# A change to a kernel

A Trainium2 kernel in raw Bass. Each change is traced through the code before it is run; then its result is given, and at the end why.

## The inputs

From the reference program:

~~~python
kernel_name = 'mk_adj_resnorm_d2_adj_r2_1b96e1'
~~~

The reference program's inputs, by name, type and shape:

~~~text
x: float32 [16, 512, 256]
adj: float32 [16, 512, 512]
nodemask: bool [16, 512]
L0_gnn_W_qkv: float32 [256, 1536]
L0_gnn_W_out: float32 [512, 256]
L0_gnn_b_out: float32 [256]
L1_gnn_Wv: float32 [256, 256]
L1_gnn_bv: float32 [256]
L1_gnn_aw: float32 [512, 1]
L1_gnn_ab: float32 [1]
L1_gnn_Wk: float32 [3, 256, 256]
L1_gnn_bk: float32 [3, 256]
~~~

## The kernel

This version passes the check below. Parts that the changes do not touch are left out, as marked.

~~~python
from contextlib import ExitStack
import concourse.bass as bass
from concourse import mybir
P = 128
F32 = mybir.dt.float32
F32R = mybir.dt.float32r
BF16 = mybir.dt.bfloat16
U8 = mybir.dt.uint8
ALU = mybir.AluOpType
ACT = mybir.ActivationFunctionType
HEADS = 8
DH = 64
GAIN = 0.33
SCORE_SCALE = DH ** -0.5
SLOPE = 0.2
EPS_NORM = 1e-5
EPS_SUM = 1e-12
MASKED = 1e30
LOWEST = -3.0e38
LAYER0_JOBS = [
    (-3, "x_transpose", 0), (-3, "x_transpose", 1), (-2, "query", 0), (-2, "key", 0),
    (0, "value", 0), (1, "value", 1), (2, "value", 2), (3, "value", 3),
    (5, "query", 1), (6, "key", 1), (13, "query", 2), (14, "key", 2), (21, "query", 3), (22, "key", 3),
    (26, "mixed_value", 0), (27, "mixed_value", 1),
    (28, "adj_transpose", 0), (29, "adj_transpose", 1), (30, "adj_transpose", 2), (31, "adj_transpose", 3),
    (34, "adj_product", 0), (35, "adj_product", 1), (35, "adj_product", 2), (35, "adj_product", 3),
    (37, "out_product", 0), (37, "out_product", 1)]
LAYER1_JOBS = [
    (3, "x1_transpose", 0), (4, "x1_transpose", 1),
    (7, "hop0", 0), (7, "hop0", 1), (8, "hop0", 2), (8, "hop0", 3), (9, "source_score", 0),
    (10, "hop12", 0), (11, "hop12", 1), (12, "hop12", 2), (15, "hop12", 3),
    (17, "diffuse2", 0), (18, "diffuse2", 1), (19, "diffuse2", 2), (20, "diffuse2", 3),
    (23, "diffuse1", 0), (24, "diffuse1", 1), (25, "diffuse1", 2), (25, "diffuse1", 3)]
LAYER0_SIDE = [(30, "edge_split", 0), (31, "edge_split", 1), (32, "edge_split", 2), (33, "edge_split", 3),
               (29, "head_split", 0), (29, "head_split", 1), (33, "head_split", 2), (36, "head_split", 3)]
LAYER1_SIDE = [(0, "moments0", 0), (1, "normalize0", 0),
               (10, "edge_score", 0), (10, "edge_score", 1), (11, "alpha_exp", 0), (11, "alpha_exp", 1),
               (12, "alpha_split", 0), (12, "alpha_split", 1), (12, "edge_score", 2), (12, "edge_score", 3),
               (13, "alpha_exp", 2), (13, "alpha_exp", 3), (14, "alpha_split", 2), (14, "alpha_split", 3),
               (21, "hop1_split", 0), (22, "hop1_split", 1), (27, "moments1", 0), (28, "normalize1", 0)]
SPLITS = ("x_transpose", "query", "key", "value", "mixed_value", "x1_transpose", "hop12",
          "edge_split", "head_split", "alpha_split", "hop1_split")
RING = 3
SLOTS = range(-3, 38)
UNITS_END = 32
class Plan:
    def __init__(self, layer0, layer1, offset):
        jobs = (LAYER0_JOBS if layer0 else []) + (LAYER1_JOBS if layer1 else [])
        side = (LAYER0_SIDE if layer0 else []) + (LAYER1_SIDE if layer1 else [])
        self.jobs = sorted(jobs, key=lambda j: j[0])
        self.layer0, self.layer1 = layer0, layer1
        self.slots = {slot: [j[1:] for j in self.jobs if j[0] == slot] for slot in SLOTS}
        self.side = {slot: [j[1:] for j in side if j[0] == slot] for slot in SLOTS}
        self.order = {j[1:]: n for n, j in enumerate(self.jobs)}
        self.bank = {j[1:]: (n + offset) % RING for n, j in enumerate(self.jobs)}
        self.taken = {slot: [] for slot in SLOTS}
        for slot, *j in self.jobs:
            self.taken[slot + 1 if 0 <= slot < UNITS_END else slot].append(tuple(j))
        split = [j for slot in SLOTS for j in self.side[slot] + self.taken[slot] if j[0] in SPLITS]
        self.split = {j: n for n, j in enumerate(split)}
FULL = Plan(True, True, 0)
FIRST = Plan(True, False, (-len(LAYER0_JOBS)) % RING)
LAST = Plan(False, True, 0)
assert len(FULL.jobs) % RING == 0
class Signal:
    def __init__(self, sem, first, full):
        self.sem, self.first, self.full = sem, first, full
    def total(self, step, count, unit=1):
        if isinstance(step, int):
            return ((0 if step == 0 else self.first + (step - 1) * self.full) + count) * unit
        assert self.first + count > 0, "a wait on a register must be on a value above zero"
        return step * (self.full * unit) + (self.first - self.full + count) * unit
    def wait(self, eng, step, count, unit=1):
        value = self.total(step, count, unit)
        if not isinstance(value, int) or value > 0:
            eng.wait_ge(self.sem, value)
def graph_layers(nc, x, adj, nodemask, w_qkv, w_out, b_out, w_v, b_v, att_w, att_b, w_k, b_k, out):
    B, N, D = x.shape
    NT = N // P
    KT = D // P
    HD = HEADS * DH
    HT = HD // P
    PAIRS = HEADS // 2
    UNITS = HEADS * NT
    HOPS = w_k.shape[0]
    BUFS = 3
    assert UNITS == UNITS_END and NT == 4 and KT == 2 and HT == 4 and HOPS == 3 and N == 512
    ctx = ExitStack()
    with ctx:
        def sb(name, shape, dt=F32):
            return ctx.enter_context(nc.sbuf_tensor(name, shape, dt))
        def sem(name):
            return ctx.enter_context(nc.semaphore(name))
        def every(name, count):
            return Signal(sem(name), count, count)
        def layer1_only(name, count):
            return Signal(sem(name), 0, count)
        x_in = sb("x_in", [P, NT, D])
        adj_in = sb("adj_in", [P, NT, N])
        mask_in = sb("mask_in", [P, N], U8)
        mix = sb("mix", [P, NT, D])
        x_hi, x_lo = sb("x_hi", [P, KT, N], F32R), sb("x_lo", [P, KT, N], F32R)
        q_hi, q_lo = sb("q_hi", [P, 2, N], F32R), sb("q_lo", [P, 2, N], F32R)
        k_hi, k_lo = sb("k_hi", [P, 2, N], F32R), sb("k_lo", [P, 2, N], F32R)
        value = sb("value", [P, NT, HEADS, 2, DH], F32R)
# ... lines 106 to 116 left out
        heads = sb("heads", [P, HT, N])
        adj_t = sb("adj_t", [P, NT, N])
        edge_hi, edge_lo = sb("edge_hi", [P, NT, N], F32R), sb("edge_lo", [P, NT, N], F32R)
        edge = sb("edge", [P, 2, N])
        x1 = sb("x1", [P, NT, D])
        x1_hi, x1_lo = sb("x1_hi", [P, KT, N], F32R), sb("x1_lo", [P, KT, N], F32R)
        y = sb("y", [P, NT, D])
        hop1 = sb("hop1", [P, NT, D])
        hop_hi, hop_lo = sb("hop_hi", [P, NT, D + 2], F32R), sb("hop_lo", [P, NT, D + 2], F32R)
# ... lines 126 to 146 left out
        def flat(t):
            return t[:, :, :].rearrange("p a b -> p (a b)")
# ... lines 149 to 170 left out
        bank = [ctx.enter_context(nc.psum_tensor(f"job_bank{i}", [P, 512], F32)) for i in range(RING)]
        score_bank = [ctx.enter_context(nc.psum_tensor(f"score_bank{i}", [P, 512], F32)) for i in range(2)]
        turned_bank = [ctx.enter_context(nc.psum_tensor(f"turned_bank{i}", [P, 512], F32)) for i in range(2)]
        out_bank = ctx.enter_context(nc.psum_tensor("out_bank", [P, 512], F32))
        def parts(name, index):
            slot = index % 2
            rows2 = slice(2 * index, 2 * index + 2)
            heads_at = (q_hi, q_lo) if slot == 0 else (k_hi, k_lo)
            return {
                "x_transpose": lambda: (x_hi[:, slot, :], x_lo[:, slot, :]),
                "x1_transpose": lambda: (x1_hi[:, slot, :], x1_lo[:, slot, :]),
                "query": lambda: (q_hi[:, slot, :], q_lo[:, slot, :]),
                "key": lambda: (k_hi[:, slot, :], k_lo[:, slot, :]),
                "value": lambda: (value[:, index, :, 0, :], value[:, index, :, 1, :]),
                "hop12": lambda: (hop_hi[:, index, 0:D], hop_lo[:, index, 0:D]),
                "hop1_split": lambda: (hop_hi[:, rows2, 0:D], hop_lo[:, rows2, 0:D]),
                "edge_split": lambda: (edge_hi[:, index, :], edge_lo[:, index, :]),
                "alpha_split": lambda: (edge_hi[:, index, :], edge_lo[:, index, :]),
                "head_split": lambda: tuple(t[:, index // 2, :] for t in heads_at),
            }[name]()
        def whole(plan, name, index):
            if name == "hop1_split":
                return hop1[:, 2 * index:2 * index + 2, :]
            if name in ("edge_split", "alpha_split"):
                return edge[:, index % 2, :]
            if name == "head_split":
                return heads[:, index, :]
            b = bank[plan.bank[name, index]]
            if name == "hop12":
                return b[:, D:2 * D]
            if name == "value":
                return b[:, :].rearrange("p (h d) -> p h d", h=HEADS)
            return b[:, :]
        x_loaded = every("x_loaded", 1)
        adj_loaded = every("adj_loaded", 1)
        mask_loaded = every("mask_loaded", 1)
        mask_read = every("mask_read", 1)
        row_masks_written = every("row_masks_written", 1)
        x_bias_written = every("x_bias_written", 1)
        job_done = Signal(sem("job_done"), len(FIRST.jobs), len(FULL.jobs))
        high_written = Signal(sem("high_written"), len(FIRST.split), len(FULL.split))
        split_written = Signal(sem("split_written"), len(FIRST.split), len(FULL.split))
        scores_done = every("scores_done", UNITS)
        max_written = every("max_written", UNITS)
        exp_bias_written = every("exp_bias_written", UNITS)
# ... lines 216 to 241 left out
        moments1 = layer1_only("moments1", 2 * NT + 1)
# ... lines 243 to 254 left out
        setup_dve = sem("setup_dve")
        setup_pe = sem("setup_pe")
        setup_hi = sem("setup_hi")
        def f32(t):
            return t.bitcast(F32)
        def halves(b):
            return b[:, :].rearrange("p (a d) -> p a d", a=2)
        block = ctx.enter_context(nc.Block())
        @block.sync
        def _(sp):
            for t in range(KT):
                sp.dma_start(wqkv_raw[t], w_qkv[t * P:(t + 1) * P, :]).then_inc(wqkv_loaded, 16)
            sp.dma_start(wout[:, :, :], w_out.rearrange("(t p) d -> p t d", p=P)).then_inc(wout_loaded, 16)
            sp.dma_start(wv_raw, w_v.rearrange("(t p) d -> p t d", p=P)).then_inc(wv_loaded, 16)
            for t in range(KT):
                sp.dma_start(wk_raw[:, t, :, :], w_k[:, t * P:(t + 1) * P, :].rearrange("k p d -> p k d")
                             ).then_inc(wk_loaded, 16)
            sp.dma_start(att_cols, att_w.rearrange("(g p) o -> p g o", p=P), allow_slow_non_contiguous=True
                         ).then_inc(small_loaded, 16)
            sp.dma_start(bv_cols, b_v.rearrange("(g p o) -> p g o", p=P, o=1), allow_slow_non_contiguous=True
                         ).then_inc(small_loaded, 16)
            sp.dma_start(att_b_all, att_b.rearrange("(a o) -> a o", a=1).broadcast_to([P, 1])
                         ).then_inc(small_loaded, 16)
            sp.dma_start(b_out_all[:, :], b_out.rearrange("(a d) -> a d", a=1).broadcast_to([P, D])
                         ).then_inc(small_loaded, 16)
            sp.dma_start(bk_raw, b_k.rearrange("(a k) d -> a k d", a=1).broadcast_to([P, HOPS, D])
                         ).then_inc(small_loaded, 16)
            sp.dma_start(mask_rows_u8, nodemask.rearrange("b (t p) -> (b t) p", p=P)
                         ).then_inc(mask_rows_loaded, 16)
            def loaded_once():
                sp.wait_ge(wqkv_loaded, 16 * KT)
            def load_graph(s, plan):
                loaded_once()
                if not isinstance(s, int) or s > 0:
                    last = plan.order["x_transpose", KT - 1] + 1
                    job_done.wait(sp, s - 1, last)
                    x_bias_written.wait(sp, s - 1, 1)
                rows = x[bass.ds(s, 1)].rearrange("b (t p) d -> p (b t) d", p=P)
                sp.dma_start(x_in[:, :, :], rows).then_inc(x_loaded.sem, 16)
                loaded_once()
                if not isinstance(s, int) or s > 0:
                    mask_read.wait(sp, s - 1, 1)
                else:
                    sp.wait_ge(setup_dve, MASK_ROWS_STEP)
                sp.dma_start(mask_in[:, :], nodemask[bass.ds(s, 1)].broadcast_to([P, N])
                             ).then_inc(mask_loaded.sem, 16)
                loaded_once()
                if not isinstance(s, int) or s > 0:
                    job_done.wait(sp, s - 1, plan.order["adj_transpose", NT - 1] + 1)
                else:
                    sp.wait_ge(setup_dve, SETUP_DVE_STEPS)
                sp.dma_start(adj_in[:, :, :], adj[bass.ds(s, 1)].rearrange("b (t p) n -> p (b t) n", p=P)
                             ).then_inc(adj_loaded.sem, 16)
            def store_graph(s, g):
                loaded_once()
                out_written.wait(sp, s, 1)
                sp.dma_start(out[bass.ds(g, 1)].rearrange("b (t p) d -> p (b t) d", p=P), y[:, :, :]
                             ).then_inc(out_stored.sem, 16)
            sp.sem_inc(out_stored.sem, 16)
            load_graph(0, FIRST)
            load_graph(1, FIRST)
            with sp.Fori(2, B) as s:
                load_graph(s, FULL)
                store_graph(s - 1, s - 2)
            store_graph(B - 1, B - 2)
            store_graph(B, B - 1)
            out_stored.wait(sp, B, 1, 16)
        @block.tensor
        def _(pe):
            def split_product(dst, pairs, first=True):
                for n, (a_hi, a_lo, b_hi, b_lo) in enumerate(pairs):
                    nc.tensor.matmul(dst, a_hi, b_hi, start=(n == 0), stop=False)
                    nc.tensor.matmul(dst, a_hi, b_lo, start=False, stop=False)
                    last = nc.tensor.matmul(dst, a_lo, b_hi, start=False, stop=(n == len(pairs) - 1))
                return last
# ... lines 330 to 360 left out
            def bank_read(plan, name, index):
                if name in SPLITS:
                    return split_written, plan.split[name, index] + 1
                return {"adj_transpose": edge_exp_written, "adj_product": adj_part_written,
                        "out_product": mix_written, "hop0": hop0_written, "source_score": edge_score_written,
                        "diffuse2": hop1_written, "diffuse1": hops_summed
                        }[name], NT if name == "source_score" else index + 1
            def begin(plan, s, name, index):
                n = plan.order[name, index] - RING
                if n >= 0:
                    signal, count = bank_read(plan, *plan.jobs[n][1:])
                    signal.wait(pe, s, count)
                elif not isinstance(s, int) or s > 0:
                    signal, count = bank_read(FULL, *LAYER0_JOBS[n][1:])
                    signal.wait(pe, s - 1, count)
                return bank[plan.bank[name, index]]
            def split_ready(plan, s, name, index):
                split_written.wait(pe, s, plan.split[name, index] + 1)
            def tile(index):
                return slice(index * P, (index + 1) * P)
            def job(plan, s, name, index):
                done = job_done.sem
                b = begin(plan, s, name, index)
                if name in ("x_transpose", "x1_transpose", "adj_transpose"):
                    if index == 0:
                        if name == "x_transpose":
                            x_loaded.wait(pe, s, 1, 16)
                        elif name == "adj_transpose":
                            adj_loaded.wait(pe, s, 1, 16)
                        else:
                            x1_written.wait(pe, s, NT)
                    src = {"x_transpose": x_in, "x1_transpose": x1, "adj_transpose": adj_in}[name]
                    for t in range(NT):
# ... lines 394 to 398 left out
                    last = split_product(b[:, :], [(wqkv_hi[:, t, kind, tile(index)], wqkv_lo[:, t, kind, tile(index)],
                                                    x_hi[:, t, :], x_lo[:, t, :]) for t in range(KT)])
                elif name == "value":
                    last = split_product(b[:, :], [(x_hi[:, t, tile(index)], x_lo[:, t, tile(index)],
                                                    wqkv_hi[:, t, 2, :], wqkv_lo[:, t, 2, :]) for t in range(KT)])
                elif name == "mixed_value":
                    for half in range(2):
# ... lines 406 to 415 left out
                elif name == "out_product":
                    if index == 0:
                        split_ready(plan, s, "head_split", HT - 1)
                    for half in range(2):
                        rows = tile(2 * index + half)
                        last = split_product(b[:, half * D:(half + 1) * D],
                                             [tuple(part[:, rows] for part in parts("head_split", t))
                                              + (wout_hi[:, t, :], wout_lo[:, t, :]) for t in range(HT)])
                elif name == "hop0":
                    if index == 0:
# ... lines 426 to 446 left out
            def score(s, plan, u):
                h, i = divmod(u, NT)
                pair, rows = h // 2, slice((h % 2) * DH, (h % 2 + 1) * DH)
                if i == 0 and h % 2 == 0:
                    split_ready(plan, s, "key", pair)
                max_written.wait(pe, s, u - 1)
                split_product(score_bank[u % 2][:, :],
                              [(q_hi[rows, pair % 2, tile(i)], q_lo[rows, pair % 2, tile(i)],
                                k_hi[rows, pair % 2, :], k_lo[rows, pair % 2, :])]).then_inc(scores_done.sem, 1)
            def turn(s, u):
                probs_written.wait(pe, s, u + 1)
# ... lines 458 to 461 left out
            def weigh(s, plan, h, half):
                if h == 0 and half == 0:
                    split_ready(plan, s, "value", NT - 1)
                if half == 0:
                    head_written.wait(pe, s, h)
                turned_split.wait(pe, s, NT * h + 2 * half + 2)
                cols = slice(half * 2 * P, (half + 1) * 2 * P)
                for j in range(NT):
                    both = value[:, j, h, :, :].rearrange("p a d -> p (a d)")
                    nc.tensor.matmul(out_bank[:, cols], both, turned_hi[:, j, cols], start=(j == 0), stop=False)
                    last = nc.tensor.matmul(out_bank[:, cols], both, turned_lo[:, j, cols], start=False,
                                            stop=(j == NT - 1))
                last.then_inc(half_done.sem, 1)
            def step(s, plan):
                for slot in SLOTS:
                    if plan.layer0 and 0 <= slot - 2 < UNITS:
                        turn(s, slot - 2)
                    if plan.layer0 and 0 <= slot < UNITS:
                        score(s, plan, slot)
                    for name, index in plan.slots[slot]:
                        job(plan, s, name, index)
                    h, half = divmod(slot - 5, NT)
                    if plan.layer0 and half % 2 == 0 and 0 <= h < HEADS:
                        weigh(s, plan, h, half // 2)
            step(0, FIRST)
            with pe.Fori(1, B) as s:
                step(s, FULL)
            step(B, LAST)
        @block.scalar
        def _(act):
            for t in range(KT):
                act.wait_ge(wqkv_loaded, 16 * KT)
                cols = wqkv_raw[t].rearrange("p (h i d) -> p i h d", h=HEADS, i=3)
                nc.scalar.activation(wvh[:, t, :].rearrange("p (h d) -> p h d", h=HEADS), cols[:, 2], ACT.Copy
# ... lines 496 to 514 left out
            def split(plan, s, name, index):
                if name in plan_banks:
                    job_done.wait(act, s, plan.order[name, index] + 1)
                elif name == "edge_split":
                    edge_written.wait(act, s, index + 1)
                    if index == 0 and plan.layer1:
                        job_done.wait(act, s, plan.order["diffuse1", NT - 1] + 1)
                elif name == "alpha_split":
                    alpha_written.wait(act, s, index + 1)
                elif name == "hop1_split":
                    hop1_written.wait(act, s, 2 * index + 2)
                    job_done.wait(act, s, plan.order["diffuse2", NT - 1] + 1)
                elif name == "head_split":
                    head_written.wait(act, s, 2 * index + 2)
                    scores_done.wait(act, s, UNITS - 2 * NT if index < 2 else UNITS)
                if name == "mixed_value":
                    b = bank[plan.bank[name, index]]
                    for half in range(2):
                        t = 2 * index + half
                        last = nc.scalar.activation(mixed_hi[:, t, :], b[:, half * D:(half + 1) * D], ACT.Identity,
                                                    scale=row_mask[:, t:t + 1])
                    last.then_inc(high_written.sem, 1)
                    return
                if name == "hop12":
                    nc.scalar.activation(hop1[:, index, :], bank[plan.bank[name, index]][:, 0:D], ACT.Copy)
                high, _ = parts(name, index)
                nc.scalar.activation(high, whole(plan, name, index), ACT.Copy).then_inc(high_written.sem, 1)
            plan_banks = {name for _, name, _ in LAYER0_JOBS + LAYER1_JOBS}
            def job(plan, s, name, index):
                if name in SPLITS:
                    split(plan, s, name, index)
                elif name == "adj_transpose":
                    b = bank[plan.bank[name, index]]
                    job_done.wait(act, s, plan.order[name, index] + 1)
                    nc.scalar.activation(adj_t[:, index, :], b[:, :], ACT.Copy)
                    if index >= 2:
                        split_written.wait(act, s, plan.split["edge_split", index - 2] + 1)
                    nc.scalar.activation(edge[:, index % 2, :], b[:, :], ACT.Exp, scale=-1.0
                                         ).then_inc(edge_exp_written.sem, 1)
                elif name == "edge_score":
                    job_done.wait(act, s, plan.order["source_score", 0] + 1)
                    hop0_written.wait(act, s, NT)
                    if index >= 2:
                        split_written.wait(act, s, plan.split["alpha_split", index - 2] + 1)
                    nc.scalar.activation(edge[:, index % 2, :], bank[plan.bank["source_score", 0]][:, :], ACT.Identity,
                                         bias=target_score[:, index:index + 1]).then_inc(edge_score_written.sem, 1)
                elif name == "alpha_exp":
                    leaky_written.wait(act, s, index + 1)
                    nc.scalar.activation(edge[:, index % 2, :], edge[:, index % 2, :], ACT.Exp
                                         ).then_inc(alpha_exp_written.sem, 1)
            def exponent(s, u):
                i, half = u % NT, probs[:, u % BUFS, :]
                exp_bias_written.wait(act, s, u + 1)
                nc.scalar.activation(half, half, ACT.Exp, bias=exp_bias[:, u % 2:u % 2 + 1],
                                     scale=row_scale[:, i:i + 1], accum_out=row_sum[:, i:i + 1]
                                     ).then_inc(exp_written.sem, 1)
            def turned(ap_of, u):
                return ap_of[:, :, (u % NT) * P:(u % NT + 1) * P]
            def split_turned(s, u):
                probs_turned.wait(act, s, u + 1)
                half_done.wait(act, s, u // 2 - 1)
                nc.scalar.activation(turned(turned_hi, u), turned_bank[u % 2][:, :].rearrange("p (j i) -> p j i", j=NT),
                                     ACT.Copy).then_inc(turned_high.sem, 1)
            def take_head(s, h):
                rows = slice((h % 2) * DH, (h % 2 + 1) * DH)
                half_done.wait(act, s, 2 * h + 2)
                nc.scalar.activation(heads[rows, h // 2, :], out_bank[DH:2 * DH, :], ACT.Copy
                                     ).then_inc(head_low_copied.sem, 1)
            def step(s, plan):
                for slot in SLOTS:
                    if plan.layer0 and slot % NT == 0 and 0 <= slot // NT - 2 < HEADS:
                        take_head(s, slot // NT - 2)
                    for name, index in plan.side[slot] + plan.taken[slot]:
                        job(plan, s, name, index)
                    if plan.layer0 and 0 <= slot - 2 < UNITS:
                        split_turned(s, slot - 2)
                    if plan.layer0 and 0 <= slot < UNITS:
                        exponent(s, slot)
            step(0, FIRST)
            with act.Fori(1, B) as s:
                step(s, FULL)
            step(B, LAST)
        @block.vector
        def _(dve):
            setup = [0]
            def link(instruction):
                setup[0] += 1
                instruction.then_inc(setup_dve, 1)
                dve.wait_ge(setup_dve, setup[0])
# ... lines 604 to 689 left out
            def invert_sum(s, u):
                i = u % NT
                exp_written.wait(dve, s, u + 1)
                nc.vector.reciprocal(row_inv[:, i:i + 1], row_sum[:, i:i + 1]).then_inc(inv_written.sem, 1)
            def split_turned(s, u):
                cols = slice((u % NT) * P, (u % NT + 1) * P)
                turned_high.wait(dve, s, u + 1)
                nc.vector.tensor_tensor(turned_lo[:, :, cols], turned_bank[u % 2][:, :].rearrange("p (j i) -> p j i", j=NT),
                                        f32(turned_hi[:, :, cols]), ALU.subtract).then_inc(turned_split.sem, 1)
            def take_head(s, h):
                rows = slice((h % 2) * DH, (h % 2 + 1) * DH)
                head_low_copied.wait(dve, s, h + 1)
                nc.vector.tensor_tensor(heads[rows, h // 2, :], out_bank[0:DH, :], heads[rows, h // 2, :], ALU.add
                                        ).then_inc(head_written.sem, 1)
# ... lines 704 to 713 left out
            def split(plan, s, name, index):
                high_written.wait(dve, s, plan.split[name, index] + 1)
                if name == "mixed_value":
                    b = bank[plan.bank[name, index]]
                    for half in range(2):
                        t = 2 * index + half
                        last = nc.vector.scalar_tensor_tensor(
                            out=mixed_lo[:, t, :], in0=b[:, half * D:(half + 1) * D], scalar=row_mask[:, t:t + 1],
                            in1=f32(mixed_hi[:, t, :]), op0=ALU.mult, op1=ALU.subtract)
                    last.then_inc(split_written.sem, 1)
                    return
                high, low = parts(name, index)
                nc.vector.tensor_tensor(low, whole(plan, name, index), f32(high), ALU.subtract
                                        ).then_inc(split_written.sem, 1)
# ... lines 728 to 731 left out
            def job(plan, s, name, index):
# ... lines 733 to 745 left out
                                                       rstd1[:, t:t + 1], ALU.subtract, ALU.mult)
                    last.then_inc(out_written.sem, 1)
                elif name == "edge_score":
                    half = edge[:, index % 2, :]
                    edge_score_written.wait(dve, s, index + 1)
                    nc.vector.scalar_tensor_tensor(out=half, in0=half, scalar=SLOPE, in1=half,
                                                   op0=ALU.mult, op1=ALU.max).then_inc(leaky_written.sem, 1)
                elif name == "adj_product":
                    job_done.wait(dve, s, plan.order[name, index] + 1)
                    x_bias_written.wait(dve, s, 1)
                    nc.vector.scalar_tensor_tensor(
# ... lines 757 to 795 left out
            def step(s, plan):
                if plan.layer0:
                    masks(s)
                for slot in SLOTS:
                    if plan.layer0 and 0 <= slot - 3 < UNITS:
                        split_turned(s, slot - 3)
                    if plan.layer0 and 0 <= slot < UNITS:
                        score_max(s, slot)
                    if plan.layer0 and 0 <= slot - 1 < UNITS:
                        invert_sum(s, slot - 1)
                    if plan.layer0 and slot % NT == 0 and 0 <= slot // NT - 2 < HEADS:
                        take_head(s, slot // NT - 2)
                    for name, index in plan.side[slot] + plan.taken[slot]:
                        job(plan, s, name, index)
            step(0, FIRST)
            with dve.Fori(1, B) as s:
                step(s, FULL)
            step(B, LAST)
        @block.gpsimd
        def _(pool):
            nc.gpsimd.memset(ones, 1.0).then_inc(const_written, 1)
            pool.wait_ge(const_written, 1)
            nc.gpsimd.affine_select(out=ident[:, :], in_=ones, compare_op=ALU.is_equal, fill=0.0, base=0,
                                    pattern=[[-1, P]], channel_multiplier=1).then_inc(ident_written, 1)
            pool.wait_ge(small_loaded, 16 * 5)
            pool.wait_ge(setup_dve, SETUP_DVE_STEPS)
            def reciprocal_root(s, moments, rstd, var, signal):
                moments.wait(pool, s, 2 * NT + 1)
                nc.gpsimd.tensor_tensor(rstd[:, :], var[:, :], neg_half[:, :], ALU.pow).then_inc(signal.sem, 1)
            def normalize(s, u):
                i = u % NT
                inv_written.wait(pool, s, u + 1)
                nc.gpsimd.tensor_tensor(probs[:, u % BUFS, :], probs[:, u % BUFS, :],
                                        row_inv[:, i:i + 1].broadcast_to([P, N]), ALU.mult
                                        ).then_inc(probs_written.sem, 1)
            def add_bias(s, plan, t):
                if t == 0:
                    x_loaded.wait(pool, s, 1, 16)
                    if plan.layer1:
                        x1_written.wait(pool, s, NT)
                last = nc.gpsimd.tensor_tensor(mix[:, t, :], x_in[:, t, :], b_out_all[:, :], ALU.add)
                if t == NT - 1:
                    last.then_inc(x_bias_written.sem, 1)
            def step(s, plan):
                for slot in SLOTS:
                    if plan.layer0 and 0 <= slot - 1 < UNITS:
                        normalize(s, slot - 1)
                    if plan.layer0 and 5 <= slot < 5 + NT:
                        add_bias(s, plan, slot - 5)
                    for name, index in plan.side[slot] + plan.taken[slot]:
                        half = edge[:, index % 2, :]
                        if name == "moments0":
                            reciprocal_root(s, moments0, rstd0, var0, rstd0_written)
                        elif name == "moments1":
                            reciprocal_root(s, moments1, rstd1, var1, rstd1_written)
                        elif name == "alpha_exp":
                            alpha_exp_written.wait(pool, s, index + 1)
                            nc.gpsimd.tensor_tensor(half, half, adj_t[:, index, :], ALU.mult
                                                    ).then_inc(alpha_written.sem, 1)
                        elif name == "adj_transpose":
                            edge_exp_written.wait(pool, s, index + 1)
                            nc.gpsimd.tensor_tensor(half, half, adj_t[:, index, :], ALU.add
                                                    ).then_inc(edge_written.sem, 1)
            step(0, FIRST)
            with pool.Fori(1, B) as s:
                step(s, FULL)
            step(B, LAST)
MASK_ROWS_STEP = 1
PROJ_READY_STEP = MASK_ROWS_STEP + 4 + 2 + 1 + 1 + 4 + 1
ATT_PROJ_STEP = PROJ_READY_STEP + 1 + 2 + 2 + 2
SETUP_DVE_STEPS = ATT_PROJ_STEP + 6 + 2 + 8 + 4 + 2 + 3
_INS = ['x', 'adj', 'nodemask', 'L0_gnn_W_qkv', 'L0_gnn_W_out', 'L0_gnn_b_out', 'L1_gnn_Wv', 'L1_gnn_bv',
        'L1_gnn_aw', 'L1_gnn_ab', 'L1_gnn_Wk', 'L1_gnn_bk']
def kernel(**inputs):
# ... lines 870 to 875 left out
    for name in _INS:
        a = _np.ascontiguousarray(inputs[name])
        arrays[f"in_{name}_dram"] = a
        args.append(nc.dram_tensor(f"in_{name}_dram", a.shape, _mybir.dt.from_np(a.dtype), kind="ExternalInput").ap())
    shape = inputs["x"].shape
    args.append(nc.dram_tensor("out_0_dram", shape, _mybir.dt.float32, kind="ExternalOutput").ap())
# ... lines 882 to 885 left out
~~~

## The check

Each version is built for the chip and then run in the instruction-level simulator with its race detector on. The run must end, and the outputs must be finite and agree with the reference within bounds. A version can fail by a data race, a semaphore race, a deadlock, NaN or inf, wrong values, a read of memory that it has not written, or a refusal by the build. The simulator fills memory that was never written with NaN and refuses most reads of bytes that still belong to an earlier tile.

## Change 1, to the kernel above

~~~diff
--- before.py
+++ after.py
@@ -17,35 +17,35 @@
 EPS_SUM = 1e-12
 MASKED = 1e30
 LOWEST = -3.0e38
+NEXT_JOBS = [(30, "x_transpose", 0), (31, "x_transpose", 1), (32, "query", 0), (33, "key", 0)]
 LAYER0_JOBS = [
-    (-3, "x_transpose", 0), (-3, "x_transpose", 1), (-2, "query", 0), (-2, "key", 0),
     (0, "value", 0), (1, "value", 1), (2, "value", 2), (3, "value", 3),
-    (5, "query", 1), (6, "key", 1), (13, "query", 2), (14, "key", 2), (21, "query", 3), (22, "key", 3),
-    (26, "mixed_value", 0), (27, "mixed_value", 1),
-    (28, "adj_transpose", 0), (29, "adj_transpose", 1), (30, "adj_transpose", 2), (31, "adj_transpose", 3),
+    (5, "query", 1), (6, "key", 1), (13, "query", 2), (14, "key", 2), (18, "query", 3), (19, "key", 3),
+    (24, "mixed_value", 0), (25, "mixed_value", 1),
+    (27, "adj_transpose", 0), (28, "adj_transpose", 1), (29, "adj_transpose", 2), (30, "adj_transpose", 3),
     (34, "adj_product", 0), (35, "adj_product", 1), (35, "adj_product", 2), (35, "adj_product", 3),
     (37, "out_product", 0), (37, "out_product", 1)]
 LAYER1_JOBS = [
-    (3, "x1_transpose", 0), (4, "x1_transpose", 1),
-    (7, "hop0", 0), (7, "hop0", 1), (8, "hop0", 2), (8, "hop0", 3), (9, "source_score", 0),
-    (10, "hop12", 0), (11, "hop12", 1), (12, "hop12", 2), (15, "hop12", 3),
-    (17, "diffuse2", 0), (18, "diffuse2", 1), (19, "diffuse2", 2), (20, "diffuse2", 3),
-    (23, "diffuse1", 0), (24, "diffuse1", 1), (25, "diffuse1", 2), (25, "diffuse1", 3)]
+    (4, "x1_transpose", 0), (4, "x1_transpose", 1),
+    (7, "hop0", 0), (8, "hop0", 1), (9, "hop0", 2), (10, "hop0", 3), (11, "source_score", 0),
+    (12, "hop12", 0), (15, "hop12", 1), (16, "hop12", 2), (17, "hop12", 3),
+    (20, "diffuse2", 0), (21, "diffuse2", 1), (22, "diffuse2", 2), (23, "diffuse2", 3),
+    (26, "diffuse1", 0), (27, "diffuse1", 1), (28, "diffuse1", 2), (29, "diffuse1", 3)]
 LAYER0_SIDE = [(30, "edge_split", 0), (31, "edge_split", 1), (32, "edge_split", 2), (33, "edge_split", 3),
-               (29, "head_split", 0), (29, "head_split", 1), (33, "head_split", 2), (36, "head_split", 3)]
+               (26, "head_split", 0), (27, "head_split", 1), (33, "head_split", 2), (36, "head_split", 3)]
 LAYER1_SIDE = [(0, "moments0", 0), (1, "normalize0", 0),
-               (10, "edge_score", 0), (10, "edge_score", 1), (11, "alpha_exp", 0), (11, "alpha_exp", 1),
-               (12, "alpha_split", 0), (12, "alpha_split", 1), (12, "edge_score", 2), (12, "edge_score", 3),
-               (13, "alpha_exp", 2), (13, "alpha_exp", 3), (14, "alpha_split", 2), (14, "alpha_split", 3),
-               (21, "hop1_split", 0), (22, "hop1_split", 1), (27, "moments1", 0), (28, "normalize1", 0)]
+               (12, "edge_score", 0), (12, "edge_score", 1), (13, "edge_score", 2), (13, "edge_score", 3),
+               (13, "alpha_exp", 0), (14, "alpha_exp", 1), (15, "alpha_exp", 2), (16, "alpha_exp", 3),
+               (15, "alpha_split", 0), (16, "alpha_split", 1), (17, "alpha_split", 2), (18, "alpha_split", 3),
+               (25, "hop1_split", 0), (25, "hop1_split", 1), (31, "moments1", 0), (32, "normalize1", 0)]
 SPLITS = ("x_transpose", "query", "key", "value", "mixed_value", "x1_transpose", "hop12",
           "edge_split", "head_split", "alpha_split", "hop1_split")
 RING = 3
-SLOTS = range(-3, 38)
+SLOTS = range(38)
 UNITS_END = 32
 class Plan:
-    def __init__(self, layer0, layer1, offset):
-        jobs = (LAYER0_JOBS if layer0 else []) + (LAYER1_JOBS if layer1 else [])
+    def __init__(self, layer0, layer1, following, offset):
+        jobs = (LAYER0_JOBS if layer0 else []) + (LAYER1_JOBS if layer1 else []) + (NEXT_JOBS if following else [])
         side = (LAYER0_SIDE if layer0 else []) + (LAYER1_SIDE if layer1 else [])
         self.jobs = sorted(jobs, key=lambda j: j[0])
         self.layer0, self.layer1 = layer0, layer1
@@ -55,21 +55,30 @@
         self.bank = {j[1:]: (n + offset) % RING for n, j in enumerate(self.jobs)}
         self.taken = {slot: [] for slot in SLOTS}
         for slot, *j in self.jobs:
-            self.taken[slot + 1 if 0 <= slot < UNITS_END else slot].append(tuple(j))
+            self.taken[slot + 1 if slot < UNITS_END else slot].append(tuple(j))
         split = [j for slot in SLOTS for j in self.side[slot] + self.taken[slot] if j[0] in SPLITS]
         self.split = {j: n for n, j in enumerate(split)}
-FULL = Plan(True, True, 0)
-FIRST = Plan(True, False, (-len(LAYER0_JOBS)) % RING)
-LAST = Plan(False, True, 0)
+FULL = Plan(True, True, True, 0)
 assert len(FULL.jobs) % RING == 0
+FIRST = Plan(True, False, True, -len(LAYER0_JOBS + NEXT_JOBS))
+BEFORE = Plan(False, False, True, -len(LAYER0_JOBS + 2 * NEXT_JOBS))
+FINAL = Plan(True, True, False, 0)
+LAST = Plan(False, True, False, len(FINAL.jobs))
+BEFORE.previous, FIRST.previous, FULL.previous, FINAL.previous, LAST.previous = None, BEFORE, FULL, FULL, FINAL
+assert [j[1:] for j in FIRST.jobs[-RING:]] == [j[1:] for j in FULL.jobs[-RING:]]
+assert not any(j[1] in SPLITS for j in FULL.jobs[-RING:])
 class Signal:
-    def __init__(self, sem, first, full):
-        self.sem, self.first, self.full = sem, first, full
+    def __init__(self, sem, before, first, full, last, final):
+        self.sem, self.before, self.first, self.full, self.last, self.final = sem, before, first, full, last, final
     def total(self, step, count, unit=1):
         if isinstance(step, int):
-            return ((0 if step == 0 else self.first + (step - 1) * self.full) + count) * unit
-        assert self.first + count > 0, "a wait on a register must be on a value above zero"
-        return step * (self.full * unit) + (self.first - self.full + count) * unit
+            start = 0 if step < 0 else self.before
+            start += self.first if step > 0 else 0
+            start += (min(step, self.final) - 1) * self.full if step > 1 else 0
+            start += self.last if step > self.final else 0
+            return (start + count) * unit
+        assert self.before + self.first + count > 0, "a wait on a register must be on a value above zero"
+        return step * (self.full * unit) + (self.before + self.first - self.full + count) * unit
     def wait(self, eng, step, count, unit=1):
         value = self.total(step, count, unit)
         if not isinstance(value, int) or value > 0:
@@ -92,9 +101,11 @@
         def sem(name):
             return ctx.enter_context(nc.semaphore(name))
         def every(name, count):
-            return Signal(sem(name), count, count)
+            return Signal(sem(name), 0, count, count, count, B - 1)
         def layer1_only(name, count):
-            return Signal(sem(name), 0, count)
+            return Signal(sem(name), 0, 0, count, count, B - 1)
+        def planned(name, count):
+            return Signal(sem(name), count(BEFORE), count(FIRST), count(FULL), count(FINAL), B - 1)
         x_in = sb("x_in", [P, NT, D])
         adj_in = sb("adj_in", [P, NT, N])
         mask_in = sb("mask_in", [P, N], U8)
@@ -117,7 +128,7 @@
         heads = sb("heads", [P, HT, N])
         adj_t = sb("adj_t", [P, NT, N])
         edge_hi, edge_lo = sb("edge_hi", [P, NT, N], F32R), sb("edge_lo", [P, NT, N], F32R)
-        edge = sb("edge", [P, 2, N])
+        edge = sb("edge", [P, 3, N])
         x1 = sb("x1", [P, NT, D])
         x1_hi, x1_lo = sb("x1_hi", [P, KT, N], F32R), sb("x1_lo", [P, KT, N], F32R)
         y = sb("y", [P, NT, D])
@@ -172,10 +183,13 @@
         score_bank = [ctx.enter_context(nc.psum_tensor(f"score_bank{i}", [P, 512], F32)) for i in range(2)]
         turned_bank = [ctx.enter_context(nc.psum_tensor(f"turned_bank{i}", [P, 512], F32)) for i in range(2)]
         out_bank = ctx.enter_context(nc.psum_tensor("out_bank", [P, 512], F32))
+        def edge_tile(layer, index):
+            if index < 3:
+                return edge[:, index, :]
+            return heads[:, HT - 1, :] if layer == 1 else edge[:, 0, :]
         def parts(name, index):
             slot = index % 2
             rows2 = slice(2 * index, 2 * index + 2)
-            heads_at = (q_hi, q_lo) if slot == 0 else (k_hi, k_lo)
             return {
                 "x_transpose": lambda: (x_hi[:, slot, :], x_lo[:, slot, :]),
                 "x1_transpose": lambda: (x1_hi[:, slot, :], x1_lo[:, slot, :]),
@@ -186,15 +200,21 @@
                 "hop1_split": lambda: (hop_hi[:, rows2, 0:D], hop_lo[:, rows2, 0:D]),
                 "edge_split": lambda: (edge_hi[:, index, :], edge_lo[:, index, :]),
                 "alpha_split": lambda: (edge_hi[:, index, :], edge_lo[:, index, :]),
-                "head_split": lambda: tuple(t[:, index // 2, :] for t in heads_at),
+                "head_split": lambda: (x1_hi[:, slot, :], x1_lo[:, slot, :]) if index < KT else
+                                      (hop_hi[:, 2 * slot:2 * slot + 2, 0:D], hop_lo[:, 2 * slot:2 * slot + 2, 0:D]),
             }[name]()
+        def head_rows(t, i):
+            if t < KT:
+                return x1_hi[:, t, i * P:(i + 1) * P], x1_lo[:, t, i * P:(i + 1) * P]
+            cols = slice((i % 2) * P, (i % 2 + 1) * P)
+            return tuple(part[:, 2 * (t - KT) + i // 2, cols] for part in (hop_hi, hop_lo))
         def whole(plan, name, index):
             if name == "hop1_split":
                 return hop1[:, 2 * index:2 * index + 2, :]
             if name in ("edge_split", "alpha_split"):
-                return edge[:, index % 2, :]
+                return edge_tile(0 if name == "edge_split" else 1, index)
             if name == "head_split":
-                return heads[:, index, :]
+                return heads[:, index, :] if index < KT else heads[:, index, :].rearrange("p (a d) -> p a d", a=2)
             b = bank[plan.bank[name, index]]
             if name == "hop12":
                 return b[:, D:2 * D]
@@ -207,9 +227,9 @@
         mask_read = every("mask_read", 1)
         row_masks_written = every("row_masks_written", 1)
         x_bias_written = every("x_bias_written", 1)
-        job_done = Signal(sem("job_done"), len(FIRST.jobs), len(FULL.jobs))
-        high_written = Signal(sem("high_written"), len(FIRST.split), len(FULL.split))
-        split_written = Signal(sem("split_written"), len(FIRST.split), len(FULL.split))
+        job_done = planned("job_done", lambda plan: len(plan.jobs))
+        high_written = planned("high_written", lambda plan: len(plan.split))
+        split_written = planned("split_written", lambda plan: len(plan.split))
         scores_done = every("scores_done", UNITS)
         max_written = every("max_written", UNITS)
         exp_bias_written = every("exp_bias_written", UNITS)
@@ -286,8 +306,7 @@
             def load_graph(s, plan):
                 loaded_once()
                 if not isinstance(s, int) or s > 0:
-                    last = plan.order["x_transpose", KT - 1] + 1
-                    job_done.wait(sp, s - 1, last)
+                    job_done.wait(sp, s - 1, 0)
                     x_bias_written.wait(sp, s - 1, 1)
                 rows = x[bass.ds(s, 1)].rearrange("b (t p) d -> p (b t) d", p=P)
                 sp.dma_start(x_in[:, :, :], rows).then_inc(x_loaded.sem, 16)
@@ -370,8 +389,8 @@
                 if n >= 0:
                     signal, count = bank_read(plan, *plan.jobs[n][1:])
                     signal.wait(pe, s, count)
-                elif not isinstance(s, int) or s > 0:
-                    signal, count = bank_read(FULL, *LAYER0_JOBS[n][1:])
+                elif plan.previous and -n <= len(plan.previous.jobs):
+                    signal, count = bank_read(plan.previous, *plan.previous.jobs[n][1:])
                     signal.wait(pe, s - 1, count)
                 return bank[plan.bank[name, index]]
             def split_ready(plan, s, name, index):
@@ -384,7 +403,7 @@
                 if name in ("x_transpose", "x1_transpose", "adj_transpose"):
                     if index == 0:
                         if name == "x_transpose":
-                            x_loaded.wait(pe, s, 1, 16)
+                            x_loaded.wait(pe, s + 1, 1, 16)
                         elif name == "adj_transpose":
                             adj_loaded.wait(pe, s, 1, 16)
                         else:
@@ -399,6 +418,8 @@
                     last = split_product(b[:, :], [(wqkv_hi[:, t, kind, tile(index)], wqkv_lo[:, t, kind, tile(index)],
                                                     x_hi[:, t, :], x_lo[:, t, :]) for t in range(KT)])
                 elif name == "value":
+                    if index == 0:
+                        split_written.wait(pe, s, 0)
                     last = split_product(b[:, :], [(x_hi[:, t, tile(index)], x_lo[:, t, tile(index)],
                                                     wqkv_hi[:, t, 2, :], wqkv_lo[:, t, 2, :]) for t in range(KT)])
                 elif name == "mixed_value":
@@ -417,9 +438,8 @@
                     if index == 0:
                         split_ready(plan, s, "head_split", HT - 1)
                     for half in range(2):
-                        rows = tile(2 * index + half)
                         last = split_product(b[:, half * D:(half + 1) * D],
-                                             [tuple(part[:, rows] for part in parts("head_split", t))
+                                             [head_rows(t, 2 * index + half)
                                               + (wout_hi[:, t, :], wout_lo[:, t, :]) for t in range(HT)])
                 elif name == "hop0":
                     if index == 0:
@@ -447,7 +467,9 @@
             def score(s, plan, u):
                 h, i = divmod(u, NT)
                 pair, rows = h // 2, slice((h % 2) * DH, (h % 2 + 1) * DH)
-                if i == 0 and h % 2 == 0:
+                if u == 0:
+                    split_written.wait(pe, s, 0)
+                elif i == 0 and h % 2 == 0:
                     split_ready(plan, s, "key", pair)
                 max_written.wait(pe, s, u - 1)
                 split_product(score_bank[u % 2][:, :],
@@ -483,9 +505,11 @@
                     h, half = divmod(slot - 5, NT)
                     if plan.layer0 and half % 2 == 0 and 0 <= h < HEADS:
                         weigh(s, plan, h, half // 2)
+            step(-1, BEFORE)
             step(0, FIRST)
-            with pe.Fori(1, B) as s:
+            with pe.Fori(1, B - 1) as s:
                 step(s, FULL)
+            step(B - 1, FINAL)
             step(B, LAST)
         @block.scalar
         def _(act):
@@ -526,7 +550,9 @@
                     job_done.wait(act, s, plan.order["diffuse2", NT - 1] + 1)
                 elif name == "head_split":
                     head_written.wait(act, s, 2 * index + 2)
-                    scores_done.wait(act, s, UNITS - 2 * NT if index < 2 else UNITS)
+                    if plan.layer1:
+                        used = ("hop12", NT - 1) if index < KT else ("diffuse1", NT - 1)
+                        job_done.wait(act, s, plan.order[used] + 1)
                 if name == "mixed_value":
                     b = bank[plan.bank[name, index]]
                     for half in range(2):
@@ -547,20 +573,22 @@
                     b = bank[plan.bank[name, index]]
                     job_done.wait(act, s, plan.order[name, index] + 1)
                     nc.scalar.activation(adj_t[:, index, :], b[:, :], ACT.Copy)
-                    if index >= 2:
-                        split_written.wait(act, s, plan.split["edge_split", index - 2] + 1)
-                    nc.scalar.activation(edge[:, index % 2, :], b[:, :], ACT.Exp, scale=-1.0
+                    if plan.layer1:
+                        split_written.wait(act, s, plan.split["alpha_split", index] + 1)
+                    if index == 3:
+                        split_written.wait(act, s, plan.split["edge_split", 0] + 1)
+                    nc.scalar.activation(edge_tile(0, index), b[:, :], ACT.Exp, scale=-1.0
                                          ).then_inc(edge_exp_written.sem, 1)
                 elif name == "edge_score":
                     job_done.wait(act, s, plan.order["source_score", 0] + 1)
                     hop0_written.wait(act, s, NT)
-                    if index >= 2:
-                        split_written.wait(act, s, plan.split["alpha_split", index - 2] + 1)
-                    nc.scalar.activation(edge[:, index % 2, :], bank[plan.bank["source_score", 0]][:, :], ACT.Identity,
+                    if index == 0:
+                        split_written.wait(act, s, 0)
+                    nc.scalar.activation(edge_tile(1, index), bank[plan.bank["source_score", 0]][:, :], ACT.Identity,
                                          bias=target_score[:, index:index + 1]).then_inc(edge_score_written.sem, 1)
                 elif name == "alpha_exp":
                     leaky_written.wait(act, s, index + 1)
-                    nc.scalar.activation(edge[:, index % 2, :], edge[:, index % 2, :], ACT.Exp
+                    nc.scalar.activation(edge_tile(1, index), edge_tile(1, index), ACT.Exp
                                          ).then_inc(alpha_exp_written.sem, 1)
             def exponent(s, u):
                 i, half = u % NT, probs[:, u % BUFS, :]
@@ -590,9 +618,11 @@
                         split_turned(s, slot - 2)
                     if plan.layer0 and 0 <= slot < UNITS:
                         exponent(s, slot)
+            step(-1, BEFORE)
             step(0, FIRST)
-            with act.Fori(1, B) as s:
+            with act.Fori(1, B - 1) as s:
                 step(s, FULL)
+            step(B - 1, FINAL)
             step(B, LAST)
         @block.vector
         def _(dve):
@@ -746,7 +776,7 @@
                                                        rstd1[:, t:t + 1], ALU.subtract, ALU.mult)
                     last.then_inc(out_written.sem, 1)
                 elif name == "edge_score":
-                    half = edge[:, index % 2, :]
+                    half = edge_tile(1, index)
                     edge_score_written.wait(dve, s, index + 1)
                     nc.vector.scalar_tensor_tensor(out=half, in0=half, scalar=SLOPE, in1=half,
                                                    op0=ALU.mult, op1=ALU.max).then_inc(leaky_written.sem, 1)
@@ -807,9 +837,11 @@
                         take_head(s, slot // NT - 2)
                     for name, index in plan.side[slot] + plan.taken[slot]:
                         job(plan, s, name, index)
+            step(-1, BEFORE)
             step(0, FIRST)
-            with dve.Fori(1, B) as s:
+            with dve.Fori(1, B - 1) as s:
                 step(s, FULL)
+            step(B - 1, FINAL)
             step(B, LAST)
         @block.gpsimd
         def _(pool):
@@ -843,7 +875,7 @@
                     if plan.layer0 and 5 <= slot < 5 + NT:
                         add_bias(s, plan, slot - 5)
                     for name, index in plan.side[slot] + plan.taken[slot]:
-                        half = edge[:, index % 2, :]
+                        half = edge_tile(0 if name == "adj_transpose" else 1, index)
                         if name == "moments0":
                             reciprocal_root(s, moments0, rstd0, var0, rstd0_written)
                         elif name == "moments1":
@@ -856,9 +888,11 @@
                             edge_exp_written.wait(pool, s, index + 1)
                             nc.gpsimd.tensor_tensor(half, half, adj_t[:, index, :], ALU.add
                                                     ).then_inc(edge_written.sem, 1)
+            step(-1, BEFORE)
             step(0, FIRST)
-            with pool.Fori(1, B) as s:
+            with pool.Fori(1, B - 1) as s:
                 step(s, FULL)
+            step(B - 1, FINAL)
             step(B, LAST)
 MASK_ROWS_STEP = 1
 PROJ_READY_STEP = MASK_ROWS_STEP + 4 + 2 + 1 + 1 + 4 + 1
~~~

### Trace

1. The diff, hunk by hunk:
- Job tables: `NEXT_JOBS` puts x_transpose 0/1, query 0 and key 0 of the following graph at slots 30 to 33. Most other slots move, and SLOTS becomes 0..37.
- Plan and Signal: new plans BEFORE and FINAL, a `previous` link, five-part totals, and `planned`.
- `edge` goes from 2 to 3 tiles; `edge_tile(1,3)` is `heads[:,3,:]` and `edge_tile(0,3)` is `edge[:,0,:]`.
- `head_split` writes x1_hi/x1_lo and hop_hi/hop_lo in place of q/k; `head_rows` reads them.
- SP: the x load waits `job_done.wait(sp, s - 1, 0)`.
- PE: `begin` uses `plan.previous`, x_transpose waits `x_loaded` of s+1, and value 0 and score 0 wait `split_written(s, 0)`.
- ACT: waits change in head_split, adj_transpose and edge_score. DVE and Pool use `edge_tile`.
- All engines run step -1 (BEFORE), 0, 1..B-2 (loop), B-1 (FINAL), B (LAST).

2. Counts and banks. LAYER0 has 4+6+2+4+4+2 = 22 jobs, LAYER1 2+4+1+4+4+4 = 19, NEXT 4. FULL is 45 (45%3 = 0, assert holds), FIRST 26, BEFORE 4, FINAL 41. BEFORE offset -30 gives banks 0,1,2,0. FIRST offset -26 begins at 1 and ends at (25-26)%3 = 2. FULL begins at 0. FINAL ends at 40%3 = 1, and LAST with offset 41 begins at 2. The ring is continuous.

3. Does `begin` name the right previous reader? FIRST n=-3..-1 gives BEFORE x_transpose 1, query 0, key 0, awaited at step -1, where `start` is 0. Loop trip s=1 really follows FIRST but uses FULL. The last three are adj_product 3, out_product 0 and out_product 1 in both, and both asserts hold. Their signals are not split counters, so their counts do not depend on the plan. FINAL follows FULL, LAST follows FINAL. Right.

4. Totals. job_done at step 0 starts at 4, step 1 at 30, step 2 at 75. With a register: s*45 + 4+26-45 = 45s-15, which gives 30 at s=1. Step B-1 starts at 30+45(B-2), and step B adds 41. `every` at B gives B times its count; `layer1_only` gives B-1 times. Both match the increments made. The final `out_stored` value with the initial `sem_inc` is unchanged.

5. Loads. BEFORE's x_transpose waits `x_loaded` 16. In step s it waits 16(s+2), graph s+1. Could SP be stuck before that load? Load x(s+1) waits job_done at the start of s (x_transpose of s finished in s-1) and `x_bias_written(s)`, which Pool posts around slot 8, needing x1 from slot 1. Before it in SP order stands the store of step s-1, which depends on step s-1 alone. x_transpose at slot 30 is later than all of these. No cycle. add_bias(s) still finds graph s in x_in because the next load waits for it.

6. Overwriting x and q/k early. x_hi's printed readers are value (slots 0-3) and query/key up to slot 19. ACT's split of x_transpose waits for that job's `job_done`, at slot 30 on PE; the Trainium skill's TensorE page says matmuls complete in program order, so earlier readers are finished. Query 0 at slot 32 writes q slot 0, last read by pair 2, units 16..23. Key 0 likewise. Query 3 at 18 writes q slot 1 after pair 1, units 8..15, and unit 24 waits `key` 3. DVE's low half waits `high_written`, so it inherits the order. Value 0 and score 0 wait the whole previous split total, which includes x_transpose and key 0. Closed.

7. Head_split storage. x1_hi is read by the layer 1 products; head_split 0/1 (slots 26, 27) wait hop12 3. hop_hi is read by diffuse; head_split 2/3 wait diffuse1 3. In FIRST no layer 1 job has run. Shape: `hop_hi[:, 2*slot:2*slot+2, 0:D]` is [P,2,256], against heads rearranged to [P,2,256]. head_rows i=3, t=2 reads row 1, columns 128..255, which is position 384..511. Columns D..D+1 stay untouched. out_product waits head_split 3, the last split in the plan. The next step's x1_transpose and hop12 splits wait jobs that PE runs after out_product.

8. Is heads[:,3] safe as edge tile 3? In step s edge_score 3 (slot 13) writes it; edge_score 0 first waited `split_written.wait(act, s, 0)`, so head_split 3 of step s-1 has been read by DVE too. Pool and DVE work on it under alpha_exp, leaky and alpha signals; alpha_split 3 is at 18. The next writer is take_head 6 at slot 32 on ACT. ACT handled adj_transpose 3 at taken slot 31, which waits `plan.split["alpha_split", index] + 1` with index 3. That closes it.

9. Edge tiles 0..2. adj_transpose i waits alpha_split i; index 3 goes to edge 0 and also waits edge_split 0, whose ACT part is at slot 30, before 31. Edge_split 0 waits edge_written 1, so Pool's add is done. The adj_t write precedes the new wait: Pool's reads for alpha ended before `alpha_written`, which ACT waited in alpha_split. edge_hi overwritten by alpha_split: ACT waited source_score of that step, after the previous adj_products on PE. Closed.

10. Deadlock, middle. k2 at slot 14 waits source_score's four edge_score_written; ACT issues these at 12 and 13, needing hop0 3 (PE 10, DVE 11) and source_score (PE 11). Alpha_exp 3 is at 16, alpha_split 3 at 18, diffuse2 from 20. hop1_split at 25 waits hop1_written 4, from DVE at 24. Diffuse1 0 at 26 follows.

11. Deadlock, tail. PE order: d1_0, t0, d1_1, t1, d1_2, t2, d1_3, t3, x0, x1, q0, k0, then adj_products. d1_3 needs t1's edge_exp (ACT 29). ACT's edge_split 0 at 30 waits d1_3 (PE 29). x0 needs t2 (ACT 30, after edge_split 0). q0 needs t3 (ACT 31), and x_transpose 1 is split at ACT and DVE slot 32, ahead of query in the taken list. k0 needs the x0 split. adj_product 2 needs k0 split at 33. take_head 6 (ACT 32) needs half_done from PE slot 31. Weigh 7 half 0 (PE 33) needs head_written 7 from DVE 32. take_head 7 at 36 precedes head_split 3. Each wait points to an earlier place.

12. Unseen parts. The waits inside the query job, masks and moments are left out, as are possible scratch views on `edge`. The 2 KiB growth per partition cannot be set against a total, since many buffers are not printed. New operands are SBUF F32 or F32R in views of forms already used; Pool touches SBUF only.

13. No fault is met. The riskiest new access is layer 1's fourth edge tile in heads[:,3], closed by the `alpha_split` wait in adj_transpose 3 ahead of take_head 6, and by `split_written(s, 0)` at edge_score 0. What remains open is SBUF space and the omitted lines. The forecast is a pass.

Verdict before the run: it passes the check (chance of passing: 77 in 100).

### Result

The version failed with a data race.

~~~text
PsumBankConflict: PSUM bank conflict (core 0): PE WRITE(job_bank0) and the earlier Activation READ(job_bank0) both use PSUM bank 0, partitions 0-31, and nothing orders them: the earlier instruction is Activation instruction #23 and engine PE is only synchronized with Activation instructions through #22.
Prior Instruction I-3101 : ACT Activation wait:S[setup_dve]>=46 out=[dt.float32r@x_hi_set:[[1024, 128], [1, 512]]] in=[dt.float32@job_bank0_set:[[512, 128], [1, 512]], 0, 1, 0] func=ActivationFunctionType.Copy  update:S[high_written]++1
Current Instruction I-170 :  PE Matmult wait:S[x_loaded]>=16 out=[dt.float32@job_bank0_set:[[512, 128], [1, 128]]] in=[dt.float32@ident_set:[[128, 128], [1, 128]], dt.float32@x_in_set:[[1024, 128], [1, 128]]] start_tensor_calc=True stop_tensor_calc=True is_transpose=True tile_size=(128, 128) tile_position=(0, 0) 
~~~

## Trying a fix

The message puts Activation #23, which reads job_bank0 into x_hi and increments `high_written`, ahead of the PE transpose that writes job_bank0 from x_in after `x_loaded` reaches 16. These are the split and the product of the same job: x_transpose 0 of BEFORE, bank 0 at offset -30. The read lists only `setup_dve`>=46, no `job_done`. ACT's `split` waits for the split's own `job_done` only `if name in plan_banks`, and that set is built from `LAYER0_JOBS + LAYER1_JOBS`. The change moved both x_transpose entries into `NEXT_JOBS`, so the name left the set; query and key remain through their later indices. Every x_transpose split therefore runs without the wait on its own `job_done`. Step 6 took that wait as present. The set must include `NEXT_JOBS`; one line restores the wait for both indices and all plans.

~~~diff
--- before.py
+++ after.py
@@ -566,5 +566,5 @@
                 high, _ = parts(name, index)
                 nc.scalar.activation(high, whole(plan, name, index), ACT.Copy).then_inc(high_written.sem, 1)
-            plan_banks = {name for _, name, _ in LAYER0_JOBS + LAYER1_JOBS}
+            plan_banks = {name for _, name, _ in LAYER0_JOBS + LAYER1_JOBS + NEXT_JOBS}
             def job(plan, s, name, index):
                 if name in SPLITS:
~~~

BEFORE's x_transpose splits now wait `job_done` 1 and 2, and later plans use their own order plus the total, so ACT reads each bank after PE has filled it. PE posts those jobs at slots 30 and 31, ahead of ACT's slots 31 and 32, so no cycle appears. No count or space changes. The remaining risk is a fault hidden by the first: likely a setup bank used earlier, or a left-out wait or shared buffer that the moved slots upset. Chance of passing: 79 in 100.

The patched version passed the check.

The run confirms that the missing name was the fault and, in the simulator, that no second fault lay behind it; the patched version was not run on a chip. The patch cures it: only the ACT waits of the x_transpose splits come back, each on its own job. It keeps the change whole and gives up no overlap but the unsafe one. The forecast's remaining risk was a guess at left-out lines, and it did not appear.

## Why change 1 failed

The rule comes from the code: ACT may read a job's bank only after that job's `job_done`, and DVE's low half follows through `high_written`. Before the change the x_transpose entries stood in `LAYER0_JOBS`, so `plan_banks` held the name and `split` waited.

The fault is one that a chip can meet (not run): x_hi could take stale bank contents. The Trainium skill's PSUM page adds that TensorE and ScalarE on one bank and quadrant at once raise `PSUM_COLLISION`, with wrong data.

The trace in hindsight. Step 6 went wrong: "ACT's split of x_transpose waits for that job's `job_done`". It assumed membership in `plan_banks` without evaluating the set. That line is printed in the kernel just below `split`, and the diff does not touch it, while step 1 had noted that `NEXT_JOBS` holds x_transpose. Listing the names in the two tables would have shown the gap.

Step 6's "DVE's low half waits `high_written`, so it inherits the order" loses its ground with it for x_transpose, since `split` had no wait on that job's `job_done` to pass on. Step 11 only places x_transpose 1's split at slot 32, ahead of query, which is true of program order, and dropping a wait cannot create a cycle. Step 13's "No fault is met" is false. Step 1's "All engines run step -1" is too wide, without bearing on the failure: the diff adds the steps on PE, ACT, DVE and Pool, while SP keeps its own sequence of loads and stores. The bank offsets, signal totals and head_split shapes in steps 2, 4 and 7 recount correctly, and the patched version leaves them as they are.

To carry over. When a change moves entries out of a table into a new one, re-evaluate every set or dictionary built from the old table, including on unchanged lines.
